# A change to a kernel

A Trainium2 kernel in raw Bass. Each change is traced through the code before it is run; then its result is given, and at the end why.

## The reference

~~~python
import numpy as np
import jax
import jax.numpy as jnp
def _softmax(x, axis=-1):
    return jax.nn.softmax(x, axis=axis)
def _gelu(x):
    return jax.nn.gelu(x, approximate=True)
def _silu(x):
    return jax.nn.silu(x)
def _sigmoid(x):
    return jax.nn.sigmoid(x)
def _layernorm(x, axis=-1, eps=1e-05):
    m = jnp.mean(x, axis=axis, keepdims=True)
    v = jnp.var(x, axis=axis, keepdims=True)
    return (x - m) / jnp.sqrt(v + eps)
def _scatter_add(tgt, idx, src, axis=0):
    return tgt.at[idx].add(src)
def _segment_sum(src, seg, n):
    return jax.ops.segment_sum(src, seg, n)
kernel_name = 'mk_adj_preln_d1_adj_r2_953be4'
def setup_inputs(seed: int=0):
    np.random.seed(seed)
    _w = jnp.asarray
    def _rec_inputs():
        import jax
        import jax.numpy as jnp
        _gk = jax.random.key(seed)
        x = -0.0005207 + 1.001 * jax.random.normal(jax.random.fold_in(_gk, 1), (8192, 128), jnp.float32)
        _a = jax.random.bernoulli(jax.random.fold_in(_gk, 2), 0.00195312, (8192, 8192))
        adj = _a.astype(jnp.int32)
        return (x, adj)
    x, adj = _rec_inputs()
    def _L0_gnn_setup():
        import jax, jax.numpy as jnp
        import numpy as np
        ALPHA = 0.2
        key = jax.random.key(seed)
        k1, k2, k3, k4 = jax.random.split(key, 4)
        N, Fin, Fout = (4096, 128, 128)
        h = jax.random.normal(k1, (N, Fin), dtype=jnp.float32)
        adj = jax.random.randint(k2, (N, N), 0, 2, dtype=jnp.int32)
        wlim = np.sqrt(6.0 / (Fin + Fout)).astype(np.float32)
        W = jax.random.uniform(k3, (Fin, Fout), dtype=jnp.float32, minval=-wlim, maxval=wlim)
        alim = np.sqrt(6.0 / (2 * Fout + 1)).astype(np.float32)
        a = jax.random.uniform(k4, (2 * Fout, 1), dtype=jnp.float32, minval=-alim, maxval=alim)
        return {'h': h, 'adj': adj, 'W': W, 'a': a}
    _L0_gnn_all = _L0_gnn_setup()
    _L0_gnn_in = {k: v for k, v in _L0_gnn_all.items() if k in ('W', 'a')}
    del _L0_gnn_all
    return {'x': x, 'adj': adj, 'L0_gnn_W': _L0_gnn_in['W'], 'L0_gnn_a': _L0_gnn_in['a']}
def reference(x, adj, L0_gnn_W, L0_gnn_a):
    import jax
    import jax.numpy as jnp
    def _L0_gnn_ref(h, adj, W, a):
        import jax, jax.numpy as jnp
        import numpy as np
        ALPHA = 0.2
        Fout = W.shape[1]
        Wh = h @ W
        a1, a2 = (a[:Fout, 0], a[Fout:, 0])
        f1 = Wh @ a1
        f2 = Wh @ a2
        e = jax.nn.leaky_relu(f1[:, None] + f2[None, :], negative_slope=ALPHA)
        e = jnp.where(adj == 0, -jnp.inf, e)
        attention = jax.nn.softmax(e, axis=1)
        h_prime = attention @ Wh
        return h_prime
    h = jnp.maximum(_layernorm(x, axis=-1), 0.0)
    x = x + _L0_gnn_ref(h, adj, L0_gnn_W, L0_gnn_a)
    return x
_drawn_inputs = setup_inputs
def setup_inputs(seed=0):
    import zlib
    import numpy as np
    out = dict(_drawn_inputs(seed))
    spreads = {}
    factors = {}
    for name, (base, spread) in spreads.items():
        noise = np.random.default_rng([zlib.crc32(name.encode()), seed]).standard_normal(out[name].shape)
        drawn = base * np.exp(spread * noise) if base else spread * noise
        out[name] = jnp.asarray(drawn.astype(out[name].dtype))
    for name, factor in factors.items():
        out[name] = (out[name] * factor).astype(out[name].dtype)
    return out
~~~

## The kernel

This version passes the check below. Parts that the changes do not touch are left out, as marked.

~~~python
import math
from contextlib import ExitStack
import concourse.bass as bass
from concourse import mybir
ALU = mybir.AluOpType
ACT = mybir.ActivationFunctionType
AX_X = mybir.AxisListType.X
F32 = mybir.dt.float32
# ... lines 9 to 14 stand in the diff
BANK = 512
CHUNK = PACK * BANK
SLOPE = 0.2
EPS = 1e-5
LOW = 2048.0
NEG = 3.0e38
F2_LIMIT = 6.0
WH_LIMITS = (2.0 ** -8, 2.0 ** 6)
SCALE = 256.0
CAP = 32000.0
# ... lines 25 to 30 stand in the diff
    NB = N // P
    NQ = NB // PACK
    NC = N // CHUNK
    KC = CHUNK // BANK
# ... lines 35 to 40 stand in the diff
    BATCHES = [(0, 1), (1, 4), (4, 8), (8, 12), (12, 16)]
    assert D == P and Fo == P and N % CHUNK == 0 and GC == NQ and UN == NQ and BATCHES[-1][1] == NQ
    def batch_of(g):
        return next(k for k, (lo, hi) in enumerate(BATCHES) if lo <= g < hi)
    with ExitStack() as ctx:
        def sb(name, shape, dt):
            return ctx.enter_context(nc.sbuf_tensor(name, shape, dt))
        def ps(name, shape, dt):
            return ctx.enter_context(nc.psum_tensor(name, shape, dt))
        def sem(name):
            return ctx.enter_context(nc.semaphore(name))
        xm = sb("xm", [P, NQ, BANK], F32)
# ... lines 53 to 59 stand in the diff
        tmp = sb("tmp", [P, 2, PACK, E1], F32)
        fin = sb("fin", [P, PACK, 2 * E1], F32)
        ident = sb("ident", [P, P], F32)
        wx = sb("wx", [P, WC], F32)
        wt = sb("wt", [P, P], F32)
        a_sb = sb("a_sb", [P, 2], F32)
        cst = sb("cst", [P, 2], F32)
        stats = sb("stats", [P, NB, 6], F32)
        small = sb("small", [P, 7, NB], F32)
        exps = sb("exps", [P, NB, 2], F32)
        packed = sb("packed", [P, NB, 2], F32)
        low = sb("low", [P, 1], F32)
        lim = sb("lim", [P, 3], F32)
# ... lines 73 to 78 stand in the diff
        stage = ps("stage", [P, 4, BANK], F32)
# ... lines 80 to 95 stand in the diff
        out_dram = out.rearrange("(q p s) d -> p q (s d)", p=P, s=PACK)
# ... lines 97 to 111 stand in the diff
            def load_x(k):
                lo, hi = BATCHES[k]
                sp.dma_start(xm[:, lo:hi, :], x_dram[:, lo:hi, :]).then_inc(x_loaded[k], 16)
            for k in range(len(BATCHES)):
                load_x(k)
            with sp.Fori(0, NQ) as q:
                sp.wait_ge(s["rows_done"], (q + 1) * PACK)
                sp.dma_start(out_dram[:, q, :], xm[:, q, :]).then_inc(s["out_stored"], 16)
            sp.wait_ge(s["flag_ready"], 1)
# ... lines 121 to 124 left out
            with sp.Else():
                sp.dma_start(xm[:], x_dram).then_inc(s["x_again"], 16)
                with sp.Fori(0, NQ) as q:
                    sp.wait_ge(s["rows_done"], NB + (q + 1) * PACK)
                    sp.dma_start(out_dram[:, q, :], xm[:, q, :]).then_inc(s["out_stored"], 16)
                sp.wait_ge(s["out_stored"], 16 * 2 * NQ)
# ... lines 131 to 137 stand in the diff
                                    pattern=[[-1, P]], channel_multiplier=1).then_inc(s["ident_ready"], 1)
# ... lines 139 to 153 stand in the diff
                pass
            with pool.Else():
                pool.wait_ge(s["transposed"], NQ * UN)
                for n in range(GC):
                    load(0, n // PACK, n % PACK)
                with pool.Fori(1, NQ) as q:
                    for c in range(NC):
                        for r in range(PACK):
                            pool.wait_ge(s["g_shift"], (q - 1) * GC + c * PACK + r + 1)
                            load(q, c, r)
        @block.tensor
# ... lines 165 to 175 stand in the diff
            def features(g, h):
                if h == 0:
                    pe.wait_ge(s["ht_ready"], g + 1)
                if g == 0 and h == 0:
                    pe.wait_ge(s["wx_ready"], 2)
                else:
                    pe.wait_ge(s["wh_ready"], 2 * g + h)
                for r in range(2):
                    k = (2 * h + r) * P
# ... lines 185 to 212 stand in the diff
                    w, t = (b * PACK + k) % NW, b * PACK + k
                    st, end = b == 0 and k == 0, b == UN - 1 and k == PACK - 1
                    def high():
                        return nc.tensor.matmul(acc[:, r, 0:2 * E1], wtv[:, w, r, 1, :], pairv[:, t, :, 0:E1],
                                                start=st, stop=end)
                    def lower():
                        return nc.tensor.matmul(acc[:, r, 0:E1], wtv[:, w, r, 0, :], pairv[:, t, 0, 0:E1],
                                                start=False, stop=False)
                    if end:
                        lower()
                        mm = high()
                    else:
                        high()
                        mm = lower()
                if b == UN - 1 and r < PACK - 1:
                    mm.then_inc(s["acc_done"], 1)
                if r == PACK - 1:
                    mm.then_inc(s["used"], 1)
            def unit(u, b, q):
                pe.wait_ge(s["weighted"], u * PACK + PACK)
                for r in range(PACK):
                    if b == 0:
                        pe.wait_ge(s["acc_free"], q * PACK - PACK + r + 1)
# ... lines 236 to 238 left out
            nc.tensor.transpose(acc[:, 0, 0:P], wx[:, 0:Fo], ident[:]).then_inc(s["wtp_ready"], 1)
            pe.wait_ge(s["wt_ready"], 1)
            pe.wait_ge(s["a_loaded"], 16)
            nc.tensor.matmul(acc[:, 1, 0:2], wt[:], a_sb[:], start=True, stop=True).then_inc(s["wap_ready"], 1)
            x_transposes(0)
# ... lines 244 to 262 stand in the diff
                pe.wait_ge(s["pair_ready"], b + 1)
                for r in range(PACK):
# ... lines 265 to 286 stand in the diff
            for k in range(3):
                mm = nc.tensor.matmul(stage[0:1, 0, k * P:(k + 1) * P], lim[:, k:k + 1], ident[:],
                                      start=(k == 0), stop=(k == 2), skip_group_check=True)
            mm.then_inc(s["limits_turned"], 1)
            pe.wait_ge(s["flag_ready"], 1)
# ... lines 292 to 294 left out
            with pe.Else():
                pe.wait_ge(s["acc_free"], NB)
# ... lines 297 to 309 stand in the diff
                        pe.wait_ge(s["g_probs"], at + 1)
                        for k in range(KC):
                            for r in range(PACK):
                                mm = nc.tensor.transpose(stage[:, k, r * P:(r + 1) * P], scoreq[:, k, r, :], ident[:])
                            mm.then_inc(s["g_tp"], 1)
                        for k in range(KC):
                            pe.wait_ge(s["g_t"], at * KC + k + 1)
                            for r in range(PACK):
                                mm = nc.tensor.matmul(acc[:, 0, 0:Fo], probt[:, k, r * P:(r + 1) * P],
# ... lines 319 to 321 left out
                        mm.then_inc(s["g_sums"], 1)
        @block.scalar
        def _(act):
            def normalise(g):
                act.wait_ge(s["ln_ready"], batch_of(g) + 1)
                if g >= 2:
                    act.wait_ge(s["xt_ready"], g - 1)
                for r in range(HALF):
                    t = g * PACK + r
                    mm = nc.scalar.activation(xn[:, g % 2, r * P:(r + 1) * P], xm[:, g, r * P:(r + 1) * P],
                                              ACT.Identity, scale=small[:, 5, t:t + 1], bias=small[:, 6, t:t + 1])
                mm.then_inc(s["xn_ready"], 1)
            def relu(g):
                act.wait_ge(s["xt_ready"], g + 1)
                if g >= 2:
                    act.wait_ge(s["whp_ready"], 2 * (g - 1))
                nc.scalar.activation(ht[:, g % 2, :], stage[:, 2, :], ACT.Relu).then_inc(s["ht_ready"], 1)
            def keep(g, h):
                act.wait_ge(s["whp_ready"], 2 * g + h + 1)
                t = g * PACK + 2 * h
                nc.scalar.activation(wh[:, t:t + 2, :],
                                     stage[:, 3, :].rearrange("p (r c) -> p r c", r=2)[:, :, 0:WC], ACT.Copy
                                     ).then_inc(s["wh_ready"], 1)
            def exponentials(g):
                if g == 0:
                    act.wait_ge(s["cst_ready"], 2)
                act.wait_ge(s["wh_ready"], 2 * g + 2)
                if g >= 2:
                    act.wait_ge(s["pair_ready"], g - 1)
                sl = slice(g * PACK, (g + 1) * PACK)
# ... lines 352 to 357 stand in the diff
                    mm = nc.scalar.activation(tmp[:, g % 2, r, 0:Fo], wh[:, g * PACK + r, 0:Fo], ACT.Identity,
                                              scale=tmp[:, g % 2, r, Fo:E1])
                mm.then_inc(s["scaled_ready"], 1)
            def high_part(g):
# ... lines 362 to 371 stand in the diff
                nc.scalar.activation(small[:, 4, sl], small[:, 1, sl], ACT.Ln).then_inc(s["log_ready"], 1)
                act.wait_ge(s["log_ready"], k + 1)
                nc.scalar.activation(small[:, 3, sl], small[:, 4, sl], ACT.Exp, scale=-0.5
                                     ).then_inc(s["root_ready"], 1)
            act.dma_start(wx[:, 0:Fo], W).then_inc(s["w_loaded"], 16)
# ... lines 377 to 380 left out
            nc.scalar.activation(wt[:], acc[:, 0, 0:P], ACT.Copy).then_inc(s["wt_ready"], 1)
            root(0)
            normalise(0)
            relu(0)
            root(1)
            normalise(1)
            keep(0, 0)
            relu(1)
            keep(0, 1)
# ... lines 390 to 396 stand in the diff
            keep(1, 1)
            exponentials(1)
            normalise(3)
# ... lines 400 to 415 stand in the diff
                    normalise(b + 4)
                if b + 2 < NQ:
                    keep(b + 2, 1)
# ... lines 419 to 436 stand in the diff
                pass
            with act.Else():
                act.wait_ge(s["weighted"], NQ * UN * PACK)
                for q in range(NQ):
                    act.wait_ge(s["rowp_ready"], NQ + q + 1)
                    nc.scalar.activation(f2q[:, q], acc[:, q % 4, :].rearrange("p (s k) -> p s k", k=P), ACT.Copy,
                                         scale=-1.0).then_inc(s["row_ready"], 1)
                with act.Fori(0, NQ) as q:
                    for n in range(GC):
# ... lines 446 to 449 left out
                        for k in range(KC):
                            act.wait_ge(s["g_tp"], at * KC + k + 1)
                            nc.scalar.activation(probt[:, k, :], stage[:, k, :], ACT.Copy).then_inc(s["g_t"], 1)
        @block.vector
        def _(dve):
            steps = [0]
            def then(ins):
                steps[0] += 1
                ins.then_inc(s["dve_step"], 1)
                dve.wait_ge(s["dve_step"], steps[0])
            def statistics(g):
                if any(lo == g for lo, hi in BATCHES):
                    dve.wait_ge(x_loaded[batch_of(g)], 16)
                for r in range(PACK):
                    ins = nc.vector.bn_stats(stats[:, g * PACK + r, :], xm[:, g, r * P:(r + 1) * P])
                if any(hi == g + 1 for lo, hi in BATCHES):
                    then(ins)
            def moments(k):
                sl = slice(BATCHES[k][0] * PACK, BATCHES[k][1] * PACK)
# ... lines 469 to 475 left out
                nc.vector.scalar_tensor_tensor(out=both, in0=both, scalar=1.0 / D, in1=square,
                                               op0=ALU.mult, op1=ALU.add).then_inc(s["var_ready"], 1)
            def inverses(k):
                sl = slice(BATCHES[k][0] * PACK, BATCHES[k][1] * PACK)
                gap, both, total, root, square, rstd, shift = (small[:, n, sl] for n in range(7))
                dve.wait_ge(s["root_ready"], k + 1)
# ... lines 482 to 486 left out
                nc.vector.scalar_tensor_tensor(out=shift, in0=total, scalar=-0.5, in1=rstd,
                                               op0=ALU.mult, op1=ALU.mult).then_inc(s["ln_ready"], 1)
            def normalise(g):
                dve.wait_ge(s["ln_ready"], batch_of(g) + 1)
                if g >= 2:
                    dve.wait_ge(s["xt_ready"], g - 1)
                for r in range(HALF, PACK):
                    t = g * PACK + r
                    ins = nc.vector.tensor_scalar(xn[:, g % 2, r * P:(r + 1) * P], xm[:, g, r * P:(r + 1) * P],
                                                  small[:, 5, t:t + 1], small[:, 6, t:t + 1], ALU.mult, ALU.add)
                ins.then_inc(s["xn_dve"], 1)
            def pack(g):
                dve.wait_ge(s["exps_ready"], g + 1)
                sl = slice(g * PACK, (g + 1) * PACK)
                then(nc.vector.tensor_scalar(packedv[:, sl, :, 1], exps[:, sl, :], CAP, CUT, ALU.min, ALU.mult))
                nc.vector.scalar_tensor_tensor(out=packedv[:, sl, :, 0], in0=exps[:, sl, :], scalar=CAP,
                                               in1=packedv[:, sl, :, 1], op0=ALU.min, op1=ALU.subtract
                                               ).then_inc(s["packed_ready"], 1)
            def low_part(g):
                dve.wait_ge(s["high_ready"], g + 1)
                sl = slice(g * PACK, (g + 1) * PACK)
# ... lines 508 to 528 stand in the diff
            moments(0)
            dve.wait_ge(s["wap_ready"], 1)
            nc.vector.tensor_copy(wx[:, Fo:E1], acc[:, 1, 0:1]).then_inc(s["wx_ready"], 1)
            nc.vector.tensor_scalar(wx[:, E1:WC], acc[:, 1, 1:2], -1.0, None, ALU.mult).then_inc(s["wx_ready"], 1)
            inverses(0)
            normalise(0)
            for g in range(1, 4):
                statistics(g)
            moments(1)
            inverses(1)
# ... lines 539 to 544 stand in the diff
            statistics(4)
            statistics(5)
            pack(1)
            statistics(6)
# ... lines 549 to 600 stand in the diff
            then(nc.vector.tensor_scalar(gs[0:1, 0:1], glim[0:1, 0:1], glim[0:1, 1:2], F2_LIMIT, ALU.max, ALU.is_le))
            then(nc.vector.tensor_scalar(gs[0:1, 1:2], glim[0:1, 2:3], square_limits[1], gs[0:1, 0:1],
                                         ALU.is_le, ALU.mult))
            nc.vector.tensor_scalar(flag[0:1, :], glim[0:1, 2:3], square_limits[0], gs[0:1, 1:2],
                                    ALU.is_ge, ALU.mult).then_inc(s["flag_ready"], 1)
            q = NQ - 1
            for r in range(PACK):
                dve.wait_ge(s["acc_free"], q * PACK + r + 1)
                then(nc.vector.scalar_tensor_tensor(out=fin[:, r, 0:E1], in0=fin[:, r, E1:2 * E1], scalar=1.0 / LOW,
                                                    in1=fin[:, r, 0:E1], op0=ALU.mult, op1=ALU.add))
                then(nc.vector.reciprocal(inv[:, r:r + 1], fin[:, r, Fo:E1]))
                o = xm[:, q, r * P:(r + 1) * P]
                nc.vector.scalar_tensor_tensor(out=o, in0=fin[:, r, 0:Fo], scalar=inv[:, r:r + 1], in1=o,
                                               op0=ALU.mult, op1=ALU.add).then_inc(s["rows_done"], 1)
            dve.wait_ge(s["flag_ready"], 1)
            fast = dve.value_load(flag[0:1, 0:1], min_val=0, max_val=1)
# ... lines 617 to 623 stand in the diff
                    nc.vector.memset(gm[:, :, 0:1], -NEG)
                    nc.vector.memset(gm[:, :, 6:7], 0.0)
                    nc.vector.memset(fin[:, :, 0:Fo], 0.0).then_inc(s["g_fin"], 1)
                    dve.wait_ge(s["g_fin"], q * 3 + 1)
                    for n in range(GC):
                        c, r, at = n // PACK, n % PACK, q * GC + n
                        t = q * PACK + r
                        f1t = wh[:, bass.ds(t, 1), Fo:E1].rearrange("p o c -> p (o c)")
# ... lines 632 to 638 stand in the diff
                        nc.vector.scalar_tensor_tensor(out=score, in0=score, scalar=SLOPE, in1=score,
                                                       op0=ALU.mult, op1=ALU.max).then_inc(s["g_step"], 1)
                        dve.wait_ge(s["g_step"], at * GS + 2)
                        nc.vector.tensor_tensor(score, score, drop, ALU.add).then_inc(s["g_step"], 1)
                        dve.wait_ge(s["g_step"], at * GS + 3)
                        nc.vector.reduce_max(m_new, score, AX_X).then_inc(s["g_step"], 1)
# ... lines 645 to 660 left out
                    nc.vector.tensor_tensor(inv[:], gm[:, :, 6], gm[:, :, 7], ALU.mult).then_inc(s["g_fin"], 1)
# ... lines 662 to 667 left out
                    for r in range(PACK):
                        y = xm[:, bass.ds(q, 1), r * P:(r + 1) * P].rearrange("p o d -> p (o d)")
                        nc.vector.scalar_tensor_tensor(out=y, in0=fin[:, r, 0:Fo], scalar=inv[:, r:r + 1], in1=y,
                                                       op0=ALU.mult, op1=ALU.add).then_inc(s["rows_done"], 1)
# ... lines 672 to 689 left out
~~~

## The check

Each version is built for the chip and then run in the instruction-level simulator with its race detector on. The run must end, and the outputs must be finite and agree with the reference within bounds. A version can fail by a data race, a semaphore race, a deadlock, NaN or inf, wrong values, a read of memory that it has not written, or a refusal by the build. The simulator fills memory that was never written with NaN and refuses most reads of bytes that still belong to an earlier tile.

## Change 1, to the kernel above

~~~diff
--- before.py
+++ after.py
@@ -9,6 +9,7 @@
 F16 = mybir.dt.float16
 BF16 = mybir.dt.bfloat16
 U8 = mybir.dt.uint8
+U16 = mybir.dt.uint16
 I32 = mybir.dt.int32
 P = 128
 PACK = 4
@@ -25,6 +26,9 @@
 CUT = 1.0 - 2.0 ** -11
 TOP = 512.0
 NORM = 1.01
+SECOND = 200.0
+SPLIT = 256.0 / SECOND
+ABOVE = 0.1
 def gat_kernel(nc, x, adj, W, a, out):
     N, D = x.shape
     Fo = W.shape[1]
@@ -35,6 +39,8 @@
     UN = NC * KC
     GC = PACK * NC
     NW = 8
+    MR = 4
+    AHEAD = 8
     HALF = PACK // 2
     E1 = Fo + 1
     WC = Fo + 2
@@ -53,7 +59,7 @@
         masks = sb("masks", [P, GC, CHUNK], U8)
         wh = sb("wh", [P, NB, WC], F32)
         pairs = sb("pairs", [P, NB, 2 * WC], F16)
-        row = sb("row", [P, N], F32)
+        marks = sb("marks", [P, MR, CHUNK], U8)
         wt_ring = sb("wt_ring", [P, NW, BANK], F32)
         xn = sb("xn", [P, 2, BANK], F32)
         ht = sb("ht", [P, 2, BANK], F32)
@@ -73,6 +79,7 @@
         glim = sb("glim", [P, 3], F32)
         gs = sb("gs", [P, 2], F32)
         flag = sb("flag", [P, 1], I32)
+        e_next = sb("e_next", [P, PACK], F32)
         inv = sb("inv", [P, PACK], F32)
         gm = sb("gm", [P, PACK, 8], F32)
         acc = ps("acc", [P, 4, BANK], F32)
@@ -80,16 +87,18 @@
         s = {n: sem(n) for n in (
             "w_loaded", "a_loaded", "x_loaded0", "x_loaded1", "x_loaded2", "x_loaded3", "x_loaded4",
             "adj_loaded0", "adj_loaded1", "adj_loaded2", "adj_loaded3",
+            "adj_second0", "adj_second1", "adj_second2", "adj_second3",
             "first_loaded0", "first_loaded1", "first_loaded2", "first_loaded3",
             "ident_zero", "ident_ready", "cst_ready", "rows_done", "out_stored", "x_again",
-            "dve_step", "var_ready", "log_ready", "root_ready", "ln_ready", "xn_ready", "xn_dve", "xt_ready", "ht_ready", "whp_ready", "wh_ready",
+            "dve_step", "var_ready", "log_ready", "root_ready", "ln_ready", "xn_ready", "xn_dve", "xn_pool", "xt_ready", "ht_ready", "whp_ready", "wh_ready",
             "wtp_ready", "wt_ready", "wap_ready", "wx_ready", "norms_ready",
-            "exps_ready", "packed_ready", "rowp_ready", "row_ready",
+            "exps_ready", "packed_ready", "e_ready", "rowp_ready", "row_ready",
             "scaled_ready", "high_ready", "pair_ready",
-            "limits_ready", "limits_turned", "flag_ready",
-            "transposed", "weighted", "used", "acc_done", "acc_free", "fin_step",
+            "second_pool", "second_ready", "mixed", "marked", "lows_scaled", "sums_ready", "inv_ready", "fin_scaled", "limits_ready", "limits_turned", "flag_ready",
+            "transposed", "weighted", "used", "acc_done", "acc_free",
             "g_fin", "g_step", "g_shift", "g_probs", "g_tp", "g_t", "g_sums")}
         adj_loaded = [s[f"adj_loaded{c}"] for c in range(NC)]
+        adj_second = [s[f"adj_second{c}"] for c in range(NC)]
         first_loaded = [s[f"first_loaded{k}"] for k in range(KC)]
         x_loaded = [s[f"x_loaded{k}"] for k in range(len(BATCHES))]
         x_dram = x.rearrange("(q p s) d -> p q (s d)", p=P, s=PACK)
@@ -97,15 +106,19 @@
         adj_dram = adj.rearrange("(q p s) (c k) -> q s c p k", p=P, s=PACK, k=CHUNK)
         adj_first = adj.rearrange("(q p s) (b k) -> q b p s k", p=P, s=PACK, k=BANK)
         words = masks.bitcast(F32)
+        edges4 = masks.bitcast(I32)[:].rearrange("p (c h a) k -> p c h a k", h=2, a=2)
+        twos = masks.bitcast(U16)[:].rearrange("p (c h a) k -> p c h a k", h=2, a=2)
         pairv = pairs[:].rearrange("p t (h c) -> p t h c", h=2)
+        wtq = wt_ring[:].rearrange("p w (h k) -> p w h k", h=2)
         wtv = wt_ring.bitcast(F16)[:].rearrange("p w (r i h) -> p w r h i", r=PACK, h=2)
         packedv = packed.bitcast(F16)[:].rearrange("p t (e h) -> p t e h", h=2)
+        split = marks.bitcast(U16)
         squares = fin[:, 0, 0:P]
-        f2q = row[:].rearrange("p (q k s) -> p q s k", k=P, s=PACK)
-        flat = pairs.bitcast(F32)[:].rearrange("p t c -> p (t c)")
-        score, drop = flat[:, 0:CHUNK], flat[:, CHUNK:2 * CHUNK]
+        row = pairs.bitcast(F32)[:].rearrange("p t c -> p (t c)")[:, 0:N]
+        f2q = row.rearrange("p (q k s) -> p q s k", k=P, s=PACK)
+        score, drop = (wt_ring[:, k * KC:(k + 1) * KC, :].rearrange("p w k -> p (w k)") for k in range(2))
         scoreq = score.rearrange("p (k i s) -> p k s i", i=P, s=PACK)
-        probt = flat[:, 2 * CHUNK:3 * CHUNK].rearrange("p (k c) -> p k c", c=BANK)
+        probt = marks.bitcast(F32)
         block = ctx.enter_context(nc.Block())
         @block.sync
         def _(sp):
@@ -131,7 +144,8 @@
         @block.gpsimd
         def _(pool):
             def load(q, c, r):
-                nc.gpsimd.dma_start(masks[:, c * PACK + r, :], adj_dram[q, r, c]).then_inc(adj_loaded[c], 16)
+                nc.gpsimd.dma_start(masks[:, c * PACK + r, :], adj_dram[q, r, c]).then_inc(
+                    adj_loaded[c] if r < 2 else adj_second[c], 16)
             nc.gpsimd.memset(ident[:], 0.0).then_inc(s["ident_zero"], 1)
             pool.wait_ge(s["ident_zero"], 1)
             nc.gpsimd.affine_select(out=ident[:], in_=ident[:], compare_op=ALU.not_equal, fill=1.0, base=0,
@@ -139,15 +153,91 @@
             for k in range(KC):
                 nc.gpsimd.dma_start(masks[:, 0:PACK, k * BANK:(k + 1) * BANK],
                                     adj_first[0, k]).then_inc(first_loaded[k], 16)
-            for c in range(1, NC):
+            def mix(u):
+                c, k = u // KC % NC, u % KC
+                if k == 0 and u >= KC:
+                    pool.wait_ge(adj_loaded[c], (u // UN + (1 if c else 0)) * 2 * 16)
+                if u < UN + KC:
+                    pool.wait_ge(s["second_pool"], u + 1)
+                else:
+                    pool.wait_ge(s["second_ready"], u + 1 - UN - KC)
+                sl = slice(k * P, (k + 1) * P)
+                nc.gpsimd.tensor_tensor(edges4[:, c, 0, :, sl], edges4[:, c, 0, :, sl], edges4[:, c, 1, :, sl],
+                                        ALU.add).then_inc(s["mixed"], 1)
+            def second(u):
+                c, k = u // KC % NC, u % KC
+                if u < KC:
+                    pool.wait_ge(first_loaded[k], 16)
+                elif k == 0:
+                    pool.wait_ge(adj_second[c], (u // UN + (1 if c else 0)) * 2 * 16)
+                sl = slice(k * BANK // 2, (k + 1) * BANK // 2)
+                nc.gpsimd.tensor_scalar(twos[:, c, 1, :, sl], twos[:, c, 1, :, sl], SECOND, None, ALU.mult
+                                        ).then_inc(s["second_pool"], 1)
+            def normalise(g):
+                pool.wait_ge(s["ln_ready"], batch_of(g) + 1)
+                pool.wait_ge(s["xt_ready"], g - 1)
+                for r in range(HALF, PACK):
+                    t = g * PACK + r
+                    ins = nc.gpsimd.tensor_scalar(xn[:, g % 2, r * P:(r + 1) * P], xm[:, g, r * P:(r + 1) * P],
+                                                  small[:, 5, t:t + 1], small[:, 6, t:t + 1], ALU.mult, ALU.add)
+                ins.then_inc(s["xn_pool"], 1)
+            def load_second(n):
+                pool.wait_ge(s["mixed"], (n - NC + 1) * KC)
+                for r in (2, 3):
+                    load(n // NC, n % NC, r)
+            def load_first(n):
+                pool.wait_ge(s["transposed"], (n - NC + 1) * KC)
+                for r in (0, 1):
+                    load(n // NC, n % NC, r)
+            def scaled(g):
+                pool.wait_ge(s["exps_ready"], g + 1)
+                nc.gpsimd.tensor_tensor(tmp[:, g % 2, :, 0:Fo], wh[:, g * PACK:(g + 1) * PACK, 0:Fo],
+                                        tmp[:, g % 2, :, Fo:E1].to_broadcast([P, PACK, Fo]), ALU.mult
+                                        ).then_inc(s["scaled_ready"], 1)
+            def sums(q):
+                pool.wait_ge(s["acc_free"], (q + 1) * PACK)
+                nc.gpsimd.tensor_scalar(fin[:, :, E1:2 * E1], fin[:, :, E1:2 * E1], 1.0 / LOW, None, ALU.mult
+                                        ).then_inc(s["lows_scaled"], 1)
+                pool.wait_ge(s["lows_scaled"], q + 1)
+                nc.gpsimd.tensor_tensor(fin[:, :, 0:E1], fin[:, :, 0:E1], fin[:, :, E1:2 * E1], ALU.add
+                                        ).then_inc(s["sums_ready"], 1)
+            def outputs(q):
+                pool.wait_ge(s["fin_scaled"], q + 1)
+                y = xm[:, q, :].rearrange("p (r k) -> p r k", r=PACK)
+                nc.gpsimd.tensor_tensor(y, fin[:, :, 0:Fo], y, ALU.add).then_inc(s["rows_done"], PACK)
+            def load_rows(c):
                 pool.wait_ge(x_loaded[c + 1], 16)
                 for r in range(PACK):
                     load(0, c, r)
-            with pool.Fori(1, NQ) as q:
-                for c in range(NC):
-                    pool.wait_ge(s["transposed"], (q - 1) * UN + (c + 1) * KC)
-                    for r in range(PACK):
-                        load(q, c, r)
+            for u in range(KC):
+                second(u)
+                mix(u)
+            for c in range(1, NC):
+                load_rows(c)
+            load_second(NC)
+            for b in range(UN):
+                if b % KC == 2:
+                    load_first(NC + b // KC)
+                if b + 1 < NQ:
+                    scaled(b + 1)
+                if b + 4 < NQ:
+                    normalise(b + 4)
+                second(b + KC)
+                mix(b + KC)
+                if b % KC == KC - 1:
+                    load_second(NC + 1 + b // KC)
+            for n in range(NC - 1, NQ * NC - 2):
+                if NC <= n < NQ * NC - NC:
+                    load_first(n + NC)
+                for k in range(KC):
+                    mix((n + 2) * KC + k)
+                if n + 2 + NC < NQ * NC:
+                    load_second(n + 2 + NC)
+                if n >= NC and n % NC == 0:
+                    sums(n // NC - 1)
+                if n >= NC and n % NC == 2:
+                    outputs(n // NC - 1)
+            outputs(NQ - 2)
             pool.wait_ge(s["flag_ready"], 1)
             fast = pool.value_load(flag[0:1, 0:1], min_val=0, max_val=1)
             with pool.If(fast):
@@ -165,11 +255,12 @@
         def _(pe):
             def x_transposes(g):
                 pe.wait_ge(s["xn_ready"], g + 1)
-                pe.wait_ge(s["xn_dve"], g + 1)
-                if g == 1 or g == 3:
+                if g < 4:
+                    pe.wait_ge(s["xn_dve"], g + 1)
+                else:
+                    pe.wait_ge(s["xn_pool"], g - 3)
+                if g:
                     pe.wait_ge(s["ht_ready"], g)
-                elif g >= 2:
-                    pe.wait_ge(s["row_ready"], 1 if g == 2 else g - 2)
                 for r in range(PACK):
                     mm = nc.tensor.transpose(stage[:, 2, r * P:(r + 1) * P], xn[:, g % 2, r * P:(r + 1) * P], ident[:])
                 mm.then_inc(s["xt_ready"], 1)
@@ -185,28 +276,17 @@
                     mm = nc.tensor.matmul(stage[:, 3, r * 256:r * 256 + WC], ht[:, g % 2, k:k + P], wx[:],
                                           start=(r == 0), stop=(r == 1), skip_group_check=True)
                 mm.then_inc(s["whp_ready"], 1)
-            def spread(g):
-                pe.wait_ge(s["packed_ready"], g + 1)
-                if g == 0:
-                    pe.wait_ge(s["ht_ready"], 2)
-                elif g + 2 < NQ:
-                    pe.wait_ge(s["ht_ready"], g + 3)
-                else:
-                    pe.wait_ge(s["row_ready"], g)
-                for r in range(PACK):
-                    t = g * PACK + r
-                    mm = nc.tensor.transpose(stage[:, 2, r * P:(r + 1) * P],
-                                             packed[:, t, 0:1].to_broadcast([P, P]), ident[:])
-                mm.then_inc(s["rowp_ready"], 1)
-            def transposes(bank, b, q, first=False):
-                c, kk = b // KC, b % KC
-                if first and c == 0:
-                    pe.wait_ge(first_loaded[kk], 16)
-                elif kk == 0:
-                    pe.wait_ge(adj_loaded[c], q * PACK * 16 + (PACK * 16 if c else 0))
+            def spread(bank):
                 for r in range(PACK):
                     mm = nc.tensor.transpose(stage[:, bank, r * P:(r + 1) * P],
-                                             words[:, c * PACK + r, kk * P:(kk + 1) * P], ident[:])
+                                             e_next[:, r:r + 1].to_broadcast([P, P]), ident[:])
+                mm.then_inc(s["rowp_ready"], 1)
+            def transposes(bank, b, u):
+                c, kk = b // KC, b % KC
+                pe.wait_ge(s["mixed"], u + 1)
+                for r in range(2):
+                    mm = nc.tensor.transpose(stage[:, bank, r * P:(r + 1) * P], words[:, c * PACK + r, kk * P:(kk + 1) * P],
+                                             ident[:])
                 mm.then_inc(s["transposed"], 1)
             def products(b, r):
                 for k in range(PACK):
@@ -244,19 +324,17 @@
             features(0, 0)
             x_transposes(1)
             features(0, 1)
-            spread(0)
-            transposes(0, 0, 0, first=True)
+            transposes(0, 0, 0)
+            pe.wait_ge(s["e_ready"], 1)
+            spread(1)
             features(1, 0)
             x_transposes(2)
             features(1, 1)
             pe.wait_ge(s["norms_ready"], 1)
             for b in range(UN):
-                if b >= 1:
-                    pe.wait_ge(s["weighted"], b * PACK)
-                if b + 1 < UN:
-                    transposes((b + 1) % 2, b + 1, 0, first=True)
-                else:
-                    transposes(0, 0, 1)
+                if b == 0:
+                    pe.wait_ge(s["marked"], 1)
+                    transposes(0, 1, 1)
                 if b + 3 < NQ:
                     x_transposes(b + 3)
                 pe.wait_ge(s["weighted"], b * PACK + PACK)
@@ -265,22 +343,31 @@
                     products(b, r)
                     if b + 2 < NQ and r == 0:
                         features(b + 2, 0)
-                    if b + 1 < NQ and r == 1:
-                        spread(b + 1)
                     if b + 2 < NQ and r == 2:
                         features(b + 2, 1)
-            transposes(1, 1, 1)
-            pe.wait_ge(s["row_ready"], NQ)
-            transposes(2, 2, 1)
-            with pe.Fori(1, NQ - 1) as q:
+                    if b == UN - 2 and r == 1:
+                        pe.wait_ge(s["wh_ready"], 2 * NQ)
+                        pe.wait_ge(s["e_ready"], 2)
+                        spread(3)
+                    if r == 2:
+                        pe.wait_ge(s["marked"], b + 2 if b + 2 < UN else UN)
+                        transposes(0 if b + 2 <= UN else 2, (b + 2) % UN, b + 2)
+            def group(q, bank):
                 for b in range(UN):
-                    pe.wait_ge(s["weighted"], (q * UN + b) * PACK)
-                    transposes((b + 3) % 4, (b + 3) % UN, q + (b + 3) // UN)
+                    pe.wait_ge(s["marked"], q * UN + b + 1)
+                    transposes(b % 2 * 2, (b + 2) % UN, q * UN + b + 2)
                     unit(q * UN + b, b, q)
+                    if b == 2:
+                        pe.wait_ge(s["weighted"], q * UN * PACK)
+                        pe.wait_ge(s["e_ready"], q + 2)
+                        spread(bank)
+            with pe.Fori(0, (NQ - 2) // 2) as p:
+                group(p * 2 + 1, 1)
+                group(p * 2 + 2, 3)
             for b in range(UN):
-                if b + 3 < UN:
-                    pe.wait_ge(s["weighted"], ((NQ - 1) * UN + b) * PACK)
-                    transposes((b + 3) % 4, b + 3, NQ - 1)
+                if b + 2 < UN:
+                    pe.wait_ge(s["marked"], (NQ - 1) * UN + b + 1)
+                    transposes(b % 2 * 2, b + 2, (NQ - 1) * UN + b + 2)
                 unit((NQ - 1) * UN + b, b, NQ - 1)
             pe.wait_ge(s["limits_ready"], 1)
             pe.wait_ge(s["weighted"], NQ * UN * PACK)
@@ -297,13 +384,13 @@
                 pe.wait_ge(s["weighted"], NQ * UN * PACK)
                 for q in range(NQ):
                     if q >= 4:
-                        pe.wait_ge(s["row_ready"], NQ + q - 3)
+                        pe.wait_ge(s["row_ready"], q - 3)
                     for r in range(PACK):
                         t = q * PACK + r
                         mm = nc.tensor.transpose(acc[:, q % 4, r * P:(r + 1) * P],
                                                  wh[:, t, E1:WC].to_broadcast([P, P]), ident[:])
                     mm.then_inc(s["rowp_ready"], 1)
-                pe.wait_ge(s["row_ready"], 2 * NQ)
+                pe.wait_ge(s["row_ready"], NQ)
                 with pe.Fori(0, NQ) as q:
                     for n in range(GC):
                         c, at = n // PACK, q * GC + n
@@ -352,6 +439,37 @@
                 nc.scalar.activation(exps[:, sl, :], wh[:, sl, Fo:WC], ACT.Exp, scale=1.0 - SLOPE, bias=cst[:, 0:1])
                 nc.scalar.activation(tmp[:, g % 2, :, Fo:E1], wh[:, sl, E1:WC], ACT.Exp, scale=-1.0,
                                      bias=cst[:, 1:2]).then_inc(s["exps_ready"], 1)
+            def unpack(bank, u, b):
+                act.wait_ge(s["transposed"], u + 1)
+                if bank or b >= MR:
+                    act.wait_ge(s["weighted"], (u + 1 - MR) * PACK)
+                nc.scalar.activation(split[:, b % MR, :].rearrange("p (s w) -> p s w", s=PACK),
+                                     stage[:, bank, 0:BANK // 2].bitcast(U8).rearrange("p (w s) -> p s w", s=PACK),
+                                     ACT.Copy, scale=SPLIT, bias=ABOVE).then_inc(s["marked"], 1)
+            def second(q, b):
+                c, k = b // KC, b % KC
+                if k == 0:
+                    act.wait_ge(adj_second[c], (q + (1 if c else 0)) * 2 * 16)
+                sl = slice(k * BANK // 2, (k + 1) * BANK // 2)
+                nc.scalar.activation(twos[:, c, 1, :, sl], twos[:, c, 1, :, sl], ACT.Copy, scale=SECOND
+                                     ).then_inc(s["second_ready"], 1)
+            def steady(q, b, more=True):
+                unpack(b % 2 * 2, q * UN + b, b)
+                if more:
+                    second(q + (b + AHEAD) // UN, (b + AHEAD) % UN)
+            def evacuate(q):
+                act.wait_ge(s["rows_done"], q * PACK)
+                for r in range(PACK):
+                    if r < PACK - 1:
+                        act.wait_ge(s["acc_done"], q * (PACK - 1) + r + 1)
+                    else:
+                        act.wait_ge(s["used"], (q + 1) * UN)
+                    nc.scalar.activation(fin[:, r, :], acc[:, r, 0:2 * E1], ACT.Copy).then_inc(s["acc_free"], 1)
+            def divided(q):
+                act.wait_ge(s["inv_ready"], q + 1)
+                for r in range(PACK):
+                    mm = nc.scalar.activation(fin[:, r, 0:Fo], fin[:, r, 0:Fo], ACT.Identity, scale=inv[:, r:r + 1])
+                mm.then_inc(s["fin_scaled"], 1)
             def scaled(g):
                 act.wait_ge(s["exps_ready"], g + 1)
                 for r in range(PACK):
@@ -362,10 +480,6 @@
                 act.wait_ge(s["scaled_ready"], g + 1)
                 nc.scalar.activation(pairv[:, g * PACK:(g + 1) * PACK, 0, 0:E1], tmp[:, g % 2],
                                      ACT.Copy, scale=1.0 / LOW).then_inc(s["high_ready"], 1)
-            def keep_row(g):
-                act.wait_ge(s["rowp_ready"], g + 1)
-                nc.scalar.activation(row[:, g * BANK:(g + 1) * BANK], stage[:, 2, :], ACT.Copy
-                                     ).then_inc(s["row_ready"], 1)
             def root(k):
                 sl = slice(BATCHES[k][0] * PACK, BATCHES[k][1] * PACK)
                 act.wait_ge(s["var_ready"], k + 1)
@@ -390,7 +504,7 @@
             exponentials(0)
             scaled(0)
             high_part(0)
-            keep_row(0)
+            unpack(0, 0, 0)
             keep(1, 0)
             normalise(2)
             relu(2)
@@ -400,16 +514,16 @@
             nc.scalar.activation(squares, acc[:, 0, 0:P], ACT.Square,
                                  accum_out=lim[:, 2:3]).then_inc(s["norms_ready"], 1)
             for b in range(UN):
-                if b + 1 < NQ:
-                    scaled(b + 1)
+                if b + 1 < UN:
+                    unpack(0, b + 1, b + 1)
+                    if b + 1 >= UN + KC - AHEAD:
+                        second(1, b + 1 + AHEAD - UN)
                 if b + 3 < NQ:
                     relu(b + 3)
                 if b + 1 < NQ:
                     high_part(b + 1)
                 if b + 2 < NQ:
                     keep(b + 2, 0)
-                if b + 1 < NQ:
-                    keep_row(b + 1)
                 if b == 0:
                     root(2)
                 if b + 4 < NQ:
@@ -419,18 +533,23 @@
                     exponentials(b + 2)
                 if b == 3 or b == 7:
                     root(3 + b // 7)
-            def evacuate(q):
-                for r in range(PACK):
-                    if r < PACK - 1:
-                        act.wait_ge(s["acc_done"], q * (PACK - 1) + r + 1)
-                    else:
-                        act.wait_ge(s["used"], (q + 1) * UN)
-                    nc.scalar.activation(fin[:, r, :], acc[:, r, 0:2 * E1], ACT.Copy).then_inc(s["acc_free"], 1)
+            steady(1, 0)
+            steady(1, 1)
             act.wait_ge(s["norms_ready"], 1)
             evacuate(0)
-            with act.Fori(1, NQ) as q:
-                act.wait_ge(s["rows_done"], q * PACK)
+            with act.Fori(1, NQ - 1) as q:
+                for b in range(2, UN):
+                    steady(q, b)
+                    if b == 8:
+                        divided(q - 1)
+                steady(q + 1, 0)
+                steady(q + 1, 1)
                 evacuate(q)
+            for b in range(2, UN):
+                steady(NQ - 1, b, more=b + AHEAD < UN)
+                if b == 8:
+                    divided(NQ - 2)
+            evacuate(NQ - 1)
             act.wait_ge(s["flag_ready"], 1)
             fast = act.value_load(flag[0:1, 0:1], min_val=0, max_val=1)
             with act.If(fast):
@@ -508,21 +627,25 @@
                 nc.vector.scalar_tensor_tensor(out=pairv[:, sl, 1, 0:E1], in0=pairv[:, sl, 0, 0:E1],
                                                scalar=-LOW, in1=tmp[:, g % 2], op0=ALU.mult,
                                                op1=ALU.add).then_inc(s["pair_ready"], 1)
-            def weights(bank, b, e_row):
-                marks = stage[:, bank, :].bitcast(U8).rearrange("p (w s) -> p s w", s=PACK)
+            def weights(bank, b):
+                edges = marks[:, b % MR, :].rearrange("p (s w h) -> p s h w", s=PACK, h=2)
+                e_row = stage[:, bank, :].rearrange("p (h k) -> p h k", h=2)
                 for k in range(PACK):
                     t = b * PACK + k
-                    nc.vector.scalar_tensor_tensor(out=wt_ring[:, t % NW, :], in0=e_row,
-                                                   scalar=packed[:, t, 1:2], in1=marks[:, k, :],
+                    nc.vector.scalar_tensor_tensor(out=wtq[:, t % NW], in0=e_row,
+                                                   scalar=packed[:, t, 1:2], in1=edges[:, k],
                                                    op0=ALU.max, op1=ALU.mult).then_inc(s["weighted"], 1)
             def first_weights(b):
                 dve.wait_ge(s["packed_ready"], b + 1)
                 if b == 0:
-                    dve.wait_ge(s["row_ready"], 1)
-                dve.wait_ge(s["transposed"], b + 1)
+                    dve.wait_ge(s["rowp_ready"], 1)
+                dve.wait_ge(s["marked"], b + 1)
                 if b >= 2:
                     dve.wait_ge(s["used"], b - 1)
-                weights(b % 2, b, row[:, 0:BANK])
+                weights(1, b)
+            def next_group(q):
+                dve.wait_ge(s["rowp_ready"], q)
+                nc.vector.tensor_copy(e_next[:], packed[:, bass.ds(q * PACK, PACK), 0]).then_inc(s["e_ready"], 1)
             nc.vector.memset(cst[:, 0:1], float(math.log(SCALE))).then_inc(s["cst_ready"], 1)
             nc.vector.memset(cst[:, 1:2], float(math.log(TOP * LOW) - F2_LIMIT)).then_inc(s["cst_ready"], 1)
             statistics(0)
@@ -539,6 +662,8 @@
             normalise(1)
             normalise(2)
             pack(0)
+            dve.wait_ge(s["packed_ready"], 1)
+            nc.vector.tensor_copy(e_next[:], packed[:, 0:PACK, 0]).then_inc(s["e_ready"], 1)
             low_part(0)
             first_weights(0)
             normalise(3)
@@ -549,52 +674,40 @@
             statistics(7)
             moments(2)
             for b in range(UN):
+                if b + 8 < NQ:
+                    statistics(b + 8)
                 if b + 1 < NQ:
                     first_weights(b + 1)
                     low_part(b + 1)
                 if b == 0:
                     inverses(2)
-                if b + 4 < NQ:
-                    normalise(b + 4)
-                if b + 8 < NQ:
-                    statistics(b + 8)
+                    next_group(1)
                 if b == 3 or b == 7:
                     moments(3 + b // 7)
                 if b + 2 < NQ:
                     pack(b + 2)
                 if b == 3 or b == 7:
                     inverses(3 + b // 7)
-            def finish(q, step):
-                if step == 0:
-                    dve.wait_ge(s["acc_free"], q * PACK + PACK)
-                    nc.vector.scalar_tensor_tensor(out=fin[:, :, 0:E1], in0=fin[:, :, E1:2 * E1],
-                                                   scalar=1.0 / LOW, in1=fin[:, :, 0:E1], op0=ALU.mult,
-                                                   op1=ALU.add).then_inc(s["fin_step"], 1)
-                if step == 1:
-                    dve.wait_ge(s["fin_step"], q * 2 + 1)
-                    nc.vector.reciprocal(inv[:], fin[:, :, Fo]).then_inc(s["fin_step"], 1)
-                if step == 2:
-                    dve.wait_ge(s["fin_step"], q * 2 + 2)
-                    for r in range(PACK):
-                        o = xm[:, bass.ds(q, 1), r * P:(r + 1) * P].rearrange("p o d -> p (o d)")
-                        nc.vector.scalar_tensor_tensor(out=o, in0=fin[:, r, 0:Fo], scalar=inv[:, r:r + 1], in1=o,
-                                                       op0=ALU.mult, op1=ALU.add).then_inc(s["rows_done"], 1)
-            def rows(q):
-                e_row = row[:, bass.ds(q * BANK, BANK)]
+            def rows(q, bank, more=True):
+                dve.wait_ge(s["rowp_ready"], q + 1)
+                if more:
+                    next_group(q + 1)
                 for b in range(UN):
                     u = q * UN + b
-                    dve.wait_ge(s["transposed"], u + 1)
+                    dve.wait_ge(s["marked"], u + 1)
                     dve.wait_ge(s["used"], u - 1)
-                    weights(b % 4, b, e_row)
-                    if 2 <= b <= 4:
-                        finish(q - 1, b - 2)
+                    weights(bank, b)
+                    if b == 6:
+                        dve.wait_ge(s["sums_ready"], q)
+                        nc.vector.reciprocal(inv[:], fin[:, :, Fo]).then_inc(s["inv_ready"], 1)
             f2 = wh[:, :, E1]
             nc.vector.reduce_max(lim[:, 0:1], f2, AX_X)
             then(nc.vector.tensor_reduce(low[:], f2, AX_X, ALU.min))
             nc.vector.tensor_scalar(lim[:, 1:2], low[:], -1.0, None, ALU.mult).then_inc(s["limits_ready"], 1)
-            dve.wait_ge(s["row_ready"], NQ)
-            with dve.Fori(1, NQ) as q:
-                rows(q)
+            with dve.Fori(0, (NQ - 2) // 2) as p:
+                rows(p * 2 + 1, 3)
+                rows(p * 2 + 2, 1)
+            rows(NQ - 1, 3, more=False)
             dve.wait_ge(s["limits_turned"], 1)
             square_limits = [v * v / (NORM * D) for v in WH_LIMITS]
             then(nc.vector.reduce_max(glim[0:1, :], stage[0:1, 0, 0:3 * P].rearrange("p (k i) -> p k i", k=3), AX_X))
@@ -617,7 +730,7 @@
             with dve.If(fast):
                 pass
             with dve.Else():
-                dve.wait_ge(s["row_ready"], 2 * NQ)
+                dve.wait_ge(s["row_ready"], NQ)
                 dve.wait_ge(s["x_again"], 16)
                 GS = 8
                 with dve.Fori(0, NQ) as q:
@@ -632,7 +745,8 @@
                         sl = slice(c * CHUNK, (c + 1) * CHUNK)
                         m_run, m_new, shift, gap = (gm[:, r, k:k + 1] for k in (0, 1, 2, 3))
                         part, scale, total, valid = (gm[:, r, k:k + 1] for k in (4, 5, 6, 7))
-                        dve.wait_ge(adj_loaded[c], NQ * PACK * 16 + q * PACK * 16 + (PACK * 16 if c else 0))
+                        loaded = adj_loaded[c] if r < 2 else adj_second[c]
+                        dve.wait_ge(loaded, NQ * 2 * 16 + q * 2 * 16 + (2 * 16 if c else 0))
                         nc.vector.tensor_scalar(drop, masks[:, n, :], 1.0, NEG, ALU.subtract, ALU.mult)
                         nc.vector.tensor_scalar(score, row[:, sl], f1t, None, ALU.add).then_inc(s["g_step"], 1)
                         dve.wait_ge(s["g_step"], at * GS + 1)
~~~

### Trace

1. The diff in order.
 - New constants `U16`, `SECOND`=200, `SPLIT`=1.28, `ABOVE`=0.1, `MR`=4, `AHEAD`=8.
 - `row` (32 KiB) goes and `marks` (8 KiB) and `e_next` arrive. Fallback row, score, drop and probt become views of `pairs`, `wt_ring` and `marks`. New semaphores.
 - Pool: `second`, `mix`, `normalise`, `scaled`, `sums`, `outputs`, split loads.
 - PE: mask transposes halve and use stage banks 0/2; `spread` uses banks 1/3.
 - ACT: `unpack`, `second`, `evacuate`, `divided`.
 - DVE: `weights` reads PSUM e_row and `marks`; `next_group`; `finish` removed.
 - The fallback's counts change.

2. Encoding. NQ=UN=GC=16, NC=KC=4. `twos` bytes are 0/1, so a u16 is at most 257, times 200 = 51400, below 65536. `mix` adds int32 words, giving bytes 0, 1, 200, 201 with no carry. A top byte of 200 makes the word negative; would Pool round it? The Trainium skill's GPSIMD page says an add with all operands of one 32-bit integer dtype is exact and wrapping. As fp32 the exponent is never 255, so the transpose meets no NaN.

3. Decode. `unpack` maps 0→0.1, 1→1.38, 200→256.1, 201→257.38. Truncated or rounded, these are 0, 1, 256, 257, so the low byte marks rows 0/1 and the high byte rows 2/3. `split` is (s, w=256). `edges` reads "(s w h) -> s h w", giving [2,256] at h*256+a*128+i, the same order as `e_row` "(h k)". Shapes agree with `wtq`.

4. Mask loads. Chunk n of rows 0/1 loads after `transposed >= (n-3)*4`, rows 2/3 after `mixed >= (n-3)*4`. Two loads each give +32. First waits: c=0 at q=1 asks for 32, c=1 at q=0 asks for 32. Coverage: load_first 4..7 in the b loop, 8..63 in the n loop; load_second 4, 5..8, then 9..63. Could a later load fill an earlier wait? Its issue depends on `mixed`, which followed `adj_loaded` and, through `second_ready`, ACT's `adj_second` wait. The counts cannot blend.

5. `second` handover. Pool handles u=0..19 and ACT u=20 on: `b+1>=12` gives second(1,4) at b=11 (u=20), up to u=23 at b=14; steady(1,0) gives u=24; steady(15,7) gives 255. `mix(20)` waits `second_ready>=1`. Exact.

6. Bank 0/2 use. u≤16 uses bank 0; u=17 bank 2; afterwards even 0, odd 2, and `steady` matches. PE overwrites for u=b+2 after `marked>=b+2` in the first phase. u=17 takes bank 2, last read by relu(15), and features(15,0) waited `ht_ready>=16`. In group q, b=0 waits marked 16q+1 and writes u=16q+2. Each overwrite follows the reader.

7. Marks ring. `if bank or b >= MR` skips the `weighted` wait at b=0 and b=2 of every later group, because `b%2*2` is 0 there. Does unpack(u=16) or (u=18) overwrite slot 0 or 2 while DVE still reads u-4? It waits `transposed>=u+1`. PE issues transpose u after unit u-3, whose wait is `weighted>=(u-2)*4`; the need is (u-3)*4. For u=16 the issue is at b=14, r=2, after weighted≥60, need 52. The chain orders it.

8. e_row banks. Group 0 in bank 1, group 1 in bank 3. spread(3) waits `wh_ready>=32` (keep(15,1) done with bank 3) and `e_ready>=2`. group(1,1) at b=2 waits weighted≥64, so DVE has left bank 1, and e_ready≥3 from rows(1). The last, group(14,3), waits weighted≥896 and e_ready≥16; rows(15,3) waits rowp_ready≥16. `next_group` rewrites `e_next` only after the prior spread. Its packed source was waited through `packed_ready`.

9. First-phase cycle? Pool b=0: scaled(1) before normalise(4), which waits ln_ready≥3. DVE reaches inverses(2) after low_part(1), needing ACT high_part(1), needing that scaled(1). root(2) follows keep(2,0), which needs PE features(2,0) and weighted≥4. PE's transpose u=2 needs mixed≥3, while 4 already exist. At Pool b=4, normalise(8) waits ln_ready≥4. DVE b=3 supplies it from statistics 8..11, marked≥5 and root(3); marked≥5 needs mixed≥5 from Pool b=0. Pool b=2 waits transposed≥4, issued in PE b=1 with mixed 4. No loop.

10. `scaled_ready` has ACT and Pool as incrementers. high_part(0) waits for 1 before exponentials(1) leads Pool to add 2, so increments are ordered. tmp reuse passes through `pair_ready` into `exps_ready`.

11. Steady cycle. rows(q) at b=6 waits sums_ready≥q from n=4q. Pool there needs transposed≥16q+4 and second_ready≥16q-8, both already supplied; acc_free≥4q follows steady(q,1). divided(q-1) after steady(q,8) waits inv_ready. outputs(q-1) at n=4q+2 follows mix to 16q+19, needing ACT's second from steady(q,11), after divided; that is free to run. evacuate(q) waits rows_done≥4q. At the end outputs(14) precedes evacuate(15), and DVE finishes q=15 after acc_free. q=0 starts with a zero wait.

12. fin and inv. sums has its own `lows_scaled` wait between its Pool instructions. reciprocal waits sums; divided waits inv; outputs waits fin_scaled; evacuate waits rows_done. inv for q is rewritten after acc_free≥4q, which follows ACT's divided(q-2). Closed.

13. DVE normalise(3) gives xn_dve 4; Pool's xn_pool counts g-3 from g=4. xn reuse waits xt_ready g-1, as its reader needs.

14. Fallback. row needs 8192 words, `pairs` has 8320. PE waits acc_free NB before the row transposes, so matmuls are finished with `pairs`. adj_loaded[0] after the fast part is 480, plus 32 = 512 = NQ*32; for the others 512+32. rowp_ready base is 16. PE is done with wt_ring. SBUF shrinks. Parts of this path are left out.

15. Forecast. The riskiest new access is unpack's unguarded marks write at b=0 and b=2, closed by PE's earlier `weighted` wait through `transposed`. Next is the exact int32 add. Nothing traced fails; a pass is expected.

Verdict before the run: it passes the check (chance of passing: 83 in 100).

### Result

The version passed the check. It also gave the right result on a Trainium2 chip.

## Why change 1 passed

A near version failed with a semaphore race:

~~~text
SemaphoreRace: Activation (I-5521) increments semaphore 150:second_ready from 15 to 16 and is not ordered after Pool (I-286)'s wait for it >= 15, which can be met by Pool (I-284) (incremented it to 15) and also by this update: on hardware the wait may pass after either.
~~~

From that version to this one:

~~~diff
--- before.py
+++ after.py
@@ -95,5 +95,5 @@
             "exps_ready", "packed_ready", "e_ready", "rowp_ready", "row_ready",
             "scaled_ready", "high_ready", "pair_ready",
-            "second_ready", "mixed", "marked", "lows_scaled", "sums_ready", "inv_ready", "fin_scaled", "limits_ready", "limits_turned", "flag_ready",
+            "second_pool", "second_ready", "mixed", "marked", "lows_scaled", "sums_ready", "inv_ready", "fin_scaled", "limits_ready", "limits_turned", "flag_ready",
             "transposed", "weighted", "used", "acc_done", "acc_free",
             "g_fin", "g_step", "g_shift", "g_probs", "g_tp", "g_t", "g_sums")}
@@ -158,5 +158,8 @@
                 if k == 0 and u >= KC:
                     pool.wait_ge(adj_loaded[c], (u // UN + (1 if c else 0)) * 2 * 16)
-                pool.wait_ge(s["second_ready"], u + 1)
+                if u < UN + KC:
+                    pool.wait_ge(s["second_pool"], u + 1)
+                else:
+                    pool.wait_ge(s["second_ready"], u + 1 - UN - KC)
                 sl = slice(k * P, (k + 1) * P)
                 nc.gpsimd.tensor_tensor(edges4[:, c, 0, :, sl], edges4[:, c, 0, :, sl], edges4[:, c, 1, :, sl],
@@ -170,5 +173,5 @@
                 sl = slice(k * BANK // 2, (k + 1) * BANK // 2)
                 nc.gpsimd.tensor_scalar(twos[:, c, 1, :, sl], twos[:, c, 1, :, sl], SECOND, None, ALU.mult
-                                        ).then_inc(s["second_ready"], 1)
+                                        ).then_inc(s["second_pool"], 1)
             def normalise(g):
                 pool.wait_ge(s["ln_ready"], batch_of(g) + 1)
~~~

The weakest place is the handover of the second-row multiply. Pool's `second(u)` covers u=0 to 19, and ACT's covers u=20 to 255. ACT may run `second(1, 4)` (u=20) at its b=11, after `unpack(0, 12, 12)` and `adj_second[1]` at 64. Those imply only `mixed` at 14, so Pool may still be at `mix(14)`.

The near version counted both engines on `second_ready`. `mix(14)` waited for 15, meant for Pool's own fifteenth multiply. The message matches this: Pool (I-284) brings the count to 15, and Activation (I-5521) goes from 15 to 16 unordered with Pool (I-286)'s wait. The match of u=14 and u=20 to those ids is likely, as the message gives no u. An early ACT increment could let `mix` add words whose multiply had not finished; that effect was not run.

Here Pool increments `second_pool`, and `if u < UN + KC` makes mixes 0 to 19 wait on it. Later mixes wait for `second_ready` at `u + 1 - UN - KC`, which only ACT increments, in its program order. Each wait then has one possible source. The rule, from the message: a wait must not be meetable by an increment that is ordered neither after it nor after the increments it counted.

The trace in hindsight. The forecast was right. Step 5 decided it, recounting u=20, 23, 24 and 255 correctly, but it checked the count and never said why two semaphores are needed. Step 15 named the marks ring as the riskiest access instead.

Step 6 is false in one place. It says that PE overwrites "after `marked>=b+2` in the first phase", but at b=15 the code waits only for `UN`, 16 rather than 17. That trip writes bank 2, which the `relu(15)` argument covers.

Step 14 leans on a fallback with left-out lines. Step 3 covers truncation and rounding without knowing which applies. The result settles that the race detector accepts the marks ring, and the chip's right result settles the decoding for the path it ran.

To carry over. When a change hands a stage from one engine to another partway, list every incrementer of the stage's semaphore and check that the new engine's first increment cannot meet a wait meant for the old engine's.
